# A change to a kernel

A Trainium2 kernel in Tile for eight cores. Each change is traced through the code before it is run; then its result is given, and at the end why.

## The inputs

From the reference program:

~~~python
kernel_name = 'mk_macaron_d1_jaxref_r8_df00b2'
~~~

The reference program's inputs, by name, type and shape, before any split over the cores:

~~~text
L0_attn_x: bfloat16 [4, 512, 128]
L0_attn_Wq: bfloat16 [128, 128]
L0_attn_Wk: bfloat16 [128, 128]
L0_attn_Wv: bfloat16 [128, 128]
L0_ffn_ln1_g: bfloat16 [128]
L0_ffn_ln1_b: bfloat16 [128]
L0_ffn_ln2_g: bfloat16 [128]
L0_ffn_ln2_b: bfloat16 [128]
L0_ffn_wq: bfloat16 [128, 128]
L0_ffn_bq: bfloat16 [128]
L0_ffn_wk: bfloat16 [128, 128]
L0_ffn_bk: bfloat16 [128]
L0_ffn_wv: bfloat16 [128, 128]
L0_ffn_bv: bfloat16 [128]
L0_ffn_wo: bfloat16 [128, 128]
L0_ffn_bo: bfloat16 [128]
L0_ffn_gate_w: bfloat16 [128, 8]
L0_ffn_gate_b: bfloat16 [8]
L0_ffn_w1: bfloat16 [8, 128, 512]
L0_ffn_b1: bfloat16 [8, 512]
L0_ffn_w2: bfloat16 [8, 512, 128]
L0_ffn_b2: bfloat16 [8, 128]
~~~

## The kernel

This version passes the check below. Parts that the changes do not touch are left out, as marked.

~~~python
import math
import concourse.bass as bass
from concourse import mybir
from concourse.libnrt import (
    TRN2_NUM_CORES_PER_NODE as NODE,
    PhysicalAddress,
    get_dma_mask_from_physical,
    logical_to_physical_core_id,
)
from concourse.kernels.custom_comms.operand import DstId, remote_transfer
F32 = mybir.dt.float32
F16 = mybir.dt.float16
BF = mybir.dt.bfloat16
I32 = mybir.dt.int32
U32 = mybir.dt.uint32
A = mybir.ActivationFunctionType
O = mybir.AluOpType
X = mybir.AxisListType.X
EPS = 1e-5
SH = 0.25
NEG = -30000.0
C1 = 35.0
RMAX, RMIN = 1e30, 1e-30
TINY = 1e-37
# ... lines 25 to 27 left out
NE = 8
E = mybir.EngineType
def input_shard_spec():
    return {}
def _arms(tc, engines):
    for arm in tc.SwitchCoreId(engines, n=2 * NODE):
        yield arm, arm.logical % 8
def _send(cc, arm, rank, sem, src, dst, n_eng):
    base = arm.logical - arm.logical % 8
    pd = logical_to_physical_core_id(base + rank, arm.node_id_4, trn_type="TRN2")
    m = get_dma_mask_from_physical(arm.pa.phys, pd)
    es = [e for e in range(16) if m >> e & 1][:n_eng]
    assert len(es) == n_eng
    pa = PhysicalAddress.from_phys(pd)
    cc.remote_dma_fused(
        [
            remote_transfer(
                dst_ids=[DstId(rid=pa.rid, pnc=pa.pnc)],
                dma_engine_mask=sum(1 << e for e in es),
                remote_sem=sem.sem,
                src=src,
                dst=dst,
            )
        ]
    )
QC = [0, 2]
PH = [[0, 1], [2, 3]]
class Kern:
    def __init__(self, tc, ins, out, cp, wp, ps_s, ps_m, ps_v):
        self.tc, self.nc, self.ins, self.out = tc, tc.nc, ins, out
        self.cp, self.wp, self.ps_s, self.ps_m, self.ps_v = cp, wp, ps_s, ps_m, ps_v
    def mps(self, shape, dt=F32):
        return self.ps_m.tile(shape, dt, tag="m", name="m")[:]
    def load(self):
        nc, tc, cp, ins = self.nc, self.tc, self.cp, self.ins
        p = lambda n: ins["L0_ffn_" + n]
        w = {n: cp.tile([128, 128], BF, name=n) for n in ("wk", "wq", "wv", "wo", "Wq", "Wk", "Wv")}
        self.w = w
        self.vb = cp.tile([128, 8], BF, name="vb")
        self.gw = cp.tile([128, 8], BF, name="gw")
        self.row = cp.tile([1, 128 + 8], BF, name="row")
        o = 0
        self.b1b = [cp.tile([128, 2048], BF, name=f"b1b{i}") for i in range(2)]
        self.b2n = cp.tile([8, 128], BF, name="b2n")
        self.bor, o = cp.tile([128, 128], BF, name="bor"), o + 128
        self.gbr = self.row[:, o : o + 8]
        self.w1 = [cp.tile([128, 4, 512], BF, name=f"w1{i}") for i in range(2)]
        self.w2 = cp.tile([128, 8, 4, 128], BF, name="w2")
# ... lines 76 to 78 left out
        S, G = nc.sync, nc.gpsimd
# ... lines 80 to 99 left out
        S.dma_start(out=self.gbr, in_=one(p("gate_b")[:]))
        S.dma_start(out=self.w2[:], in_=p("w2")[:, :, :].rearrange("e (p c) h -> p e c h", c=4))
        S.dma_start(out=self.b2n[:], in_=p("b2")[:, :])
        for n in ("Wq", "Wk", "Wv"):
            S.dma_start(out=w[n][:], in_=ins["L0_attn_" + n][:, :])
    def consts(self):
        nc, tc, cp = self.nc, self.tc, self.cp
        G, V = nc.gpsimd, nc.vector
        nc.scalar.preload_act_table_set("natural_log_exp_and_others")
        mk = cp.tile([128, 4, 4], F16, name="mk")
        G.memset(mk[:], 1.0)
        G.affine_select(out=mk[:], in_=mk[:], compare_op=O.is_ge, fill=0.0, base=0, pattern=[[-8, 4], [-32, 4]], channel_multiplier=1)
        G.affine_select(out=mk[:], in_=mk[:], compare_op=O.is_ge, fill=0.0, base=7, pattern=[[8, 4], [32, 4]], channel_multiplier=-1)
        self.ident = cp.tile([128, 128], F16, name="ident")
        G.memset(self.ident[:], 1.0)
        G.affine_select(out=self.ident[:], in_=self.ident[:], compare_op=O.is_equal, fill=0.0, base=0, pattern=[[-1, 128]], channel_multiplier=1)
        self.warm = cp.tile([128, 512], F16, name="warm")
        V.memset(self.warm[:], 0.0)
        self.eps = cp.tile([128, 2], F32, name="epst")
        V.memset(self.eps[:, 0:1], EPS)
        V.memset(self.eps[:, 1:2], EPS * EPS)
        self.mc1 = cp.tile([128, 1], F32, name="mc1")
        V.memset(self.mc1[:], -C1)
        self.mh2 = cp.tile([128, 4], F32, name="mh2")
        V.memset(self.mh2[:], -0.5)
        self.one1 = cp.tile([1, 128], F16, name="one1")
        V.memset(self.one1[:], 1.0)
        self.onesh = cp.tile([1, 128], F16, name="onesh")
        V.memset(self.onesh[:], 1.0 / (128.0 * SH))
        self.R = cp.tile([128, 68], F32, name="R")
        V.memset(self.R[:], 1.0)
        self.vaugp = [[cp.tile([128, 2, 8, 2, 9], F16, name=f"vaug{f}{c}") for c in range(2)] for f in range(2)]
        self.vaug = [[self.vaugp[f][c // 2][:, c % 2] for c in range(4)] for f in range(2)]
        self.vaug2p = [cp.tile([128, 2, 129], F16, name=f"vaug2{c}") for c in range(2)]
# ... lines 134 to 136 left out
        self.vec = cp.tile([128, 6], F32, name="vec")
        self.g1, self.b1, self.g2, self.b2, self.bq, self.bv = (self.vec[:, i : i + 1] for i in range(6))
        self.M = cp.tile([128, 16, 128], F16, name="M")
        self.mk = mk
    def masks(self, gs):
        for g in gs:
            self.nc.vector.tensor_copy(self.M[:, 4 * g : 4 * g + 4, :], self.mk[:, :, g].unsqueeze(2).to_broadcast([128, 4, 128]))
    def consts1(self):
        G = self.nc.gpsimd
        self.nc.vector.tensor_copy(self.vec[:, 0:2], self.vb[:, 0:2])
        G.tensor_copy(self.vec[:, 4:5], self.vb[:, 4:5])
    def consts2(self):
        nc, tc, cp = self.nc, self.tc, self.cp
        G, V = nc.gpsimd, nc.vector
        G.tensor_copy(self.vec[:, 2:4], self.vb[:, 2:4])
        self.identb = cp.tile([128, 128], BF, name="identb")
        G.tensor_copy(self.identb[:], self.ident[:])
        self.iot = cp.tile([128, 8], F32, name="iot")
        G.iota(self.iot[:], pattern=[[1, 8]], base=0, channel_multiplier=0, allow_small_or_imprecise_dtypes=True)
        self.mask0 = cp.tile([128, 2, 2, 128], F16, name="mask0")
        G.memset(self.mask0[:], 0.0)
        for i in range(2):
            G.affine_select(out=self.mask0[:, i, i, :], in_=self.mask0[:, i, i, :], compare_op=O.is_ge, fill=NEG, base=0, pattern=[[1, 128]], channel_multiplier=-1)
        for arm, r in _arms(tc, [mybir.EngineType.Pool]):
            h = r & 1
            G.memset(self.mask0[:, 0, 1, :], NEG if h else 0.0)
            G.memset(self.mask0[:, 1, 0, :], 0.0 if h else NEG)
        for c in range(4):
            G.memset(self.vaug2[c], 1.0)
            G.memset(self.vaug[1][c], 1.0)
    def fold_ln2(self):
        cp, nc = self.cp, self.nc
        d = cp.tile([128, 1], F32, name="dcol")
        nc.gpsimd.tensor_scalar(d[:], self.b2, 1.0 / SH, None, op0=O.mult)
        nc.gpsimd.tensor_tensor(d[:], d[:], self.g2, op=O.subtract)
        nc.gpsimd.tensor_scalar(d[:], d[:], 1.0 / 128.0, None, op0=O.mult)
        self.D = cp.tile([128, 128], F16, name="Dm")
        nc.gpsimd.tensor_scalar(self.D[:], self.ident[:], self.g2, d[:], op0=O.mult, op1=O.add)
    def fill(self, k):
        for _ in range(k):
            self.nc.tensor.matmul(self.spare, lhsT=self.warm[:, 0:128], rhs=self.warm[:, 0:128], start=False, stop=False, skip_group_check=True)
    def warm_up(self, k, last=False):
        for i in range(k):
            n = 512 if last and i == k - 1 else 160
            self.nc.tensor.matmul(self.Vb[:, 0:n], lhsT=self.warm[:, 0:128], rhs=self.warm[:, 0:n], start=True, stop=True, skip_group_check=True)
    def prep_attn2(self):
        nc, cp = self.nc, self.cp
        t = self.mps([128, 2, 128], BF)
        nc.tensor.transpose(t[:, 0, :], self.w["Wq"][:], self.identb[:])
        nc.tensor.transpose(t[:, 1, :], self.w["Wk"][:], self.identb[:])
        wt = cp.tile([128, 2, 128], BF, name="wqkT")
        nc.vector.tensor_copy(wt[:], t[:])
        yield
        a = self.mps([128, 128])
        nc.tensor.matmul(a[:], lhsT=wt[:, 0, :], rhs=wt[:, 1, :], start=True, stop=True)
        self.A2 = cp.tile([128, 128], F16, name="A2")
        nc.vector.tensor_scalar(self.A2[:], a[:], ISQ128, None, op0=O.mult)
    def prep_out(self):
        nc, cp = self.nc, self.cp
        b = self.mps([128, 128])
        nc.tensor.matmul(b[:], lhsT=self.vb[:, 5:6].to_broadcast([128, 128]), rhs=self.w["wo"][:], start=True, stop=True)
        self.bo2 = cp.tile([128, 128], F32, name="bo2")
        nc.vector.tensor_tensor(self.bo2[:], b[:], self.bor[:], op=O.add)
    def prep_moe(self):
        nc, cp = self.nc, self.cp
        self.W1 = [cp.tile([128, 512], F16, name=f"W1s{e}") for e in range(8)]
        self.GW = cp.tile([128, 8], F16, name="GWs")
        for e in range(8):
            c = self.mps([128, 512])
            nc.tensor.matmul(c[:], lhsT=self.D[:], rhs=self.w1[e // 4][:, e % 4, :], start=True, stop=True)
            nc.vector.scalar_tensor_tensor(self.W1[e][:], self.b1b[e // 4][:, e % 4 * 512 : e % 4 * 512 + 512], 1.0 / (128.0 * SH), c[:], op0=O.mult, op1=O.add)
            yield
            if e == 4:
# ... lines 210 to 217 left out
        yield
        self.a2 = self.prep_attn2()
        next(self.a2)
        yield
    def stats(self, mv, src, n=128):
        nc = self.nc
        st = self.wp.tile([128, 6], F32, tag="st", name="st", bufs=6)
        nc.vector.bn_stats(st[0:n], src)
        nc.vector.bn_aggr(mv, st[0:n])
    def rstd(self, out, var, n=128, k=1, double=False, act=True):
        nc = self.nc
        l = self.wp.tile([128, 4], F32, tag="ln", name="ln", bufs=8)[0:n, 0:k]
        if act:
            bias = self.eps[0:n, 1:2] if double else self.eps[0:n, 0:1]
            nc.scalar.activation(l, var, A.Ln, scale=1.0 + EPS if double else 1.0, bias=bias)
            nc.scalar.activation(out, l, A.Exp, scale=-0.5)
        else:
            if double:
                nc.vector.tensor_scalar(l, var, 1.0 + EPS, EPS * EPS, op0=O.mult, op1=O.add)
            else:
                nc.vector.tensor_scalar(l, var, EPS, None, op0=O.add)
            nc.gpsimd.tensor_tensor(out, l, self.mh2[0:n, 0:k], op=O.pow)
    def new_ffn(self, f, xs, qc, tag=""):
        cp = self.cp
        s = type("S", (), {})()
        s.f, s.xs, s.qc = f, xs, qc
        s.kTp = [cp.tile([128, 2, 128], F16, name=f"kT{tag}{f}{c}") for c in range(2)]
        s.kT = [s.kTp[c // 2][:, c % 2] for c in range(4)]
        s.Q = [cp.tile([128, 16, 128], F16, name=f"Q{tag}{f}{t}") for t in range(len(qc))]
        s.h0 = [cp.tile([128, 128], F32, name=f"h0{tag}{f}{t}") for t in range(len(qc))]
        s.tag = tag
        s.st, s.sums, s.ready = {}, {}, set()
        return s
    def front_mv(self, s, cs):
        k = len(cs)
        s.var = getattr(s, "var", {})
        mv = self.cp.tile([128, k, 2], F32, name=f"mvf{s.tag}{s.f}{cs[0]}")
        r = self.cp.tile([128, k], F32, name=f"rf{s.tag}{s.f}{cs[0]}")
        r0 = self.cp.tile([128, k], F32, name=f"r0f{s.tag}{s.f}{cs[0]}")
        for i, c in enumerate(cs):
            self.stats(mv[:, i, :], s.xs[c])
            s.var[c] = mv[:, i, 1:2]
            s.st[c] = (mv[:, i, 0:1], r[:, i : i + 1], r0[:, i : i + 1])
        s.sums[cs[0]] = mv, r, r0
    def front_rstd(self, s, cs, act):
        k = len(cs)
        mv, r, r0 = s.sums[cs[0]]
        self.rstd(r[:], mv[:, :, 1], k=k, double=True, act=act)
        self.rstd(r0[:], mv[:, :, 1], k=k, act=act)
    def front_stats(self, s, cs, act):
        self.front_mv(s, cs)
        self.front_rstd(s, cs, act)
    def front(self, s, c, act, between=None):
        nc, wp = self.nc, self.wp
        s.ready.add(c)
        x = s.xs[c]
        mu, r1, r0 = s.st[c]
        xn = wp.tile([128, 128], F16, tag="xnf", name="xnf", bufs=4)
        nc.vector.tensor_scalar(xn[:], x, mu, r1, op0=O.subtract, op1=O.mult)
        tp = self.mps([128, 128], F16)
        nc.tensor.transpose(tp[:], xn[:], self.ident[:])
        if between:
            between()
        hnT = wp.tile([128, 128], F16, tag="hnT", name="hnT", bufs=3)
        if act:
            nc.scalar.activation(hnT[:], tp[:], A.Identity, scale=self.g1, bias=self.b1)
        else:
            nc.vector.tensor_scalar(hnT[:], tp[:], self.g1, self.b1, op0=O.mult, op1=O.add)
        qt = s.qc.index(c) if c in s.qc else None
        n = 128 if qt is not None else 0
        kq = self.mps([128, 2, 128])
        if n:
# ... lines 290 to 293 left out
        if n:
            qb = wp.tile([128, 128], F16, tag="qb", name="qb")
            nc.vector.tensor_scalar(qb[:], kq[:, 0, 0:n], self.bq, ISQ8, op0=O.add, op1=O.mult)
        if act:
            nc.scalar.copy(s.kT[c], kq[:, 1, :])
        else:
            nc.vector.tensor_copy(s.kT[c], kq[:, 1, :])
        if n:
# ... lines 302 to 305 left out
        if n:
            nc.gpsimd.tensor_scalar(s.h0[qt][:], x[0:n], mu[0:n], r0[0:n], op0=O.subtract, op1=O.mult)
            self.plus_bo(s, qt)
        if n:
            self.heads(s, qt, qb, (2, 3))
    def scores(self, s, qt, c, gp):
        nc = self.nc
        S = self.ps_s.tile([128, 2, 512], F32, tag="S", name="S")
        for gg in range(2):
            h = 4 * (2 * gp + gg)
            nc.tensor.matmul(S[:, gg, :], lhsT=s.kT[c], rhs=s.Q[qt][:, h : h + 4, :].rearrange("p j q -> p (j q)"), start=True, stop=True)
        return S
    def exp(self, S):
        P = self.wp.tile([128, 8, 128], BF, tag="P", name="P", bufs=6)
        self.nc.scalar.activation(P[:].rearrange("p h q -> p (h q)"), S[:].rearrange("p g q -> p (g q)"), A.Exp, bias=self.mc1[:])
        return P
    def weigh(self, s, qt, c, gp, P):
        nc = self.nc
        va = self.vaug[s.f][c].rearrange("p a h e -> p a (h e)")
        for i in range(8):
            pr, hp = 4 * gp + i // 2, i % 2
            nc.tensor.matmul(self.pv[qt][:, pr, 9 * hp : 9 * hp + 9], lhsT=P[:, i, :], rhs=va[:, pr, 8 * hp : 8 * hp + 9], start=False, stop=False, skip_group_check=True)
    def stream(self, s, order, streams):
        S = []
        rest = list(order)
        def ahead(n):
            while len(S) < n and rest and rest[0][1] in s.ready:
                S.append(self.scores(s, *rest.pop(0)))
        if self.ahead:
            S, rest = self.ahead, rest[len(self.ahead) :]
        for i, st in enumerate(order):
            P = self.exp(S.pop(0))
            ahead(2)
            self.weigh(s, *st, P)
            streams(i)
            ahead(2)
    def tail(self, s, qt, dst):
        for _ in self.chain(s, qt, True):
            pass
        C = self.ch
        self.first_acc(C)
        C.acc = self.add_b2(self.mhT(C.g), C.acc)
        for e in range(8):
            m = self.mps([128, 4, 128])
            self.mid(m, e, C.xsT)
            C.acc = self.combine(e, self.down(e, self.relu(m, False))[:], C.g, C.acc, dst)
    def chain(self, s, qt, act):
        nc, wp = self.nc, self.wp
        pv = self.pv[qt % 2]
        c0 = s.f * 32 + qt % 2 * 16
        rec = self.R[:, c0 : c0 + 16].rearrange("p (a h) -> p a h", h=2)
        nc.vector.reciprocal(rec, pv[:, :, 8:10])
        on = wp.tile([128, 8, 2, 8], F16, tag="on", name="on")
        nc.vector.tensor_tensor(on[:], pv.rearrange("p a (h e) -> p a h e", h=2)[:, :, :, 0:8], rec.unsqueeze(3).to_broadcast([128, 8, 2, 8]), op=O.mult)
        yield
        tp = self.mps([128, 128], F16)
        nc.tensor.transpose(tp[:], on[:].rearrange("p a h d -> p (a h d)"), self.ident[:])
        oT = wp.tile([128, 128], F16, tag="oT", name="oT")
        nc.vector.tensor_copy(oT[:], tp[:])
        yield
        pr = self.mps([128, 128])
        nc.tensor.matmul(pr[:], lhsT=oT[:], rhs=self.w["wo"][:], start=True, stop=True)
        xff = wp.tile([128, 128], F32, tag="xff", name="xff")
        nc.vector.tensor_tensor(xff[:], pr[:], s.h0[qt][:], op=O.add)
        mv = wp.tile([128, 2], F32, tag="mv2", name="mv2")
        self.stats(mv[:], xff[:])
        r2 = wp.tile([128, 1], F32, tag="r2", name="r2")
        self.rstd(r2[:], mv[:, 1:2], act=act)
        yield
        xn2 = wp.tile([128, 128], F16, tag="xn2", name="xn2")
        nc.vector.tensor_scalar(xn2[:], xff[:], mv[:, 0:1], r2[:], op0=O.subtract, op1=O.mult)
        yield
        tp2 = self.mps([128, 128], F16)
        nc.tensor.transpose(tp2[:], xn2[:], self.ident[:])
        xsT = wp.tile([128, 128], F16, tag="xsT", name="xsT")
        nc.vector.tensor_scalar(xsT[:], tp2[:], SH, None, op0=O.add)
        yield
        g = self.onehot(self.gate(xsT))
        self.ch = type("C", (), dict(xsT=xsT, g=g, s=s, qt=qt, xff=xff))
    def first_acc(self, C):
        C.acc = self.base(C.s, C.qt, C.xff)[:]
    def new_pair(self):
        return self.ps_s.tile([128, 2, 4, 128], F32, tag="S", name="S")
    def head_experts(self, dst):
        C = self.ch
        yield
        C.m = {e: self.mps([128, 4, 128]) for e in range(2)}
        for e in range(2):
            self.mid(C.m[e], e, C.xsT)
        C.r0 = self.relu(C.m[0], False)
        self.first_acc(C)
        yield
        self.both(C, 2)
        yield
    def both(self, C, e):
        t = self.new_pair()
        for i in range(2):
            C.m[e + i] = t[:, i]
            self.mid(t[:, i], e + i, C.xsT)
    def down_over(self, C, e, mr):
        for c in range(4):
            self.nc.tensor.matmul(C.m[e][:, 0, :], lhsT=mr[:, c, :], rhs=self.w2[:, e, c, :], start=(c == 0), stop=(c == 3))
    def add(self, C, e, dst):
        C.acc = self.combine(e, C.m[e][:, 0, :], C.g, C.acc, dst)
    def together(self, C, s, dst, hooks=()):
        ch = self.chain(s, 1, True)
        go = lambda: next(ch, None)
        R = {0: C.r0}
        relu = lambda e, act=True: R.update({e: self.relu(C.m[e], act)})
        down = lambda e: self.down_over(C, e, R[e])
        add = lambda e: self.add(C, e, dst)
        add_y = lambda e: self.add_y(C, e, dst)
        go()
        for h in hooks[:1]:
            h()
        relu(1)
        down(0)
        self.both(C, 4)
        add(0)
        relu(2)
        relu(3)
        go()
        relu(4)
        relu(5)
        down(1)
        add(1)
        go()
        self.downs(C, 2, R)
        mhT = self.mhT(C.g)
        self.both(C, 6)
        relu(6)
        self.downs(C, 4, R)
        self.adds(C, 2, dst)
        go()
        relu(7)
        self.fill(4)
        add_y(4)
        go()
        add_y(5)
        if s.f == 0:
            self.nc.vector.memset(self.V, TINY)
        go()
        for h in hooks[1:]:
            h()
        N = self.ch
        N.m = {}
        self.both(N, 0)
        C.acc = self.add_b2(mhT, C.acc)
        self.both(N, 2)
        self.downs(C, 6, R)
        self.adds(C, 6, dst)
        self.first_acc(N)
        return N
    def downs(self, C, e, R):
        y = self.mps([128, 2, 128])
        for i in range(2):
            for c in range(4):
                self.nc.tensor.matmul(y[:, i, :], lhsT=R[e + i][:, c, :], rhs=self.w2[:, e + i, c, :], start=(c == 0), stop=(c == 3))
        C.y = {**getattr(C, "y", {}), e: y}
    def add_y(self, C, e, dst):
        C.acc = self.combine(e, C.y[e & 6][:, e & 1, :], C.g, C.acc, dst)
    def adds(self, C, e, dst):
        for i in range(2):
            self.add_y(C, e + i, dst)
    def mid(self, m, e, xsT):
        for c in range(4):
            self.nc.tensor.matmul(m[:, c, :], lhsT=self.W1[e][:, c::4], rhs=xsT[:], start=True, stop=True)
    def gate(self, xsT):
        lg = self.mps([128, 8])
        self.nc.tensor.matmul(lg[:], lhsT=xsT[:], rhs=self.GW[:], start=True, stop=True)
        return lg
    def onehot(self, lg):
        nc, wp = self.nc, self.wp
        lgs = wp.tile([128, 8], F32, tag="lgs", name="lgs")
        nc.vector.tensor_copy(lgs[:], lg)
        mx = wp.tile([128, 8], F32, tag="mx", name="mx")
        nc.vector.max(mx[:], lgs[:])
        ix = wp.tile([128, 8], U32, tag="ix", name="ix")
        nc.vector.max_index(ix[:], mx[:], lgs[:])
        ixf = wp.tile([128, 1], F32, tag="ixf", name="ixf")
        nc.gpsimd.tensor_copy(ixf[:], ix[:, 0:1])
        mh = wp.tile([128, 8], F32, tag="mh", name="mh")
        nc.gpsimd.tensor_scalar(mh[:], self.iot[:], ixf[:], 0.5, op0=O.is_equal, op1=O.mult)
        mh16 = wp.tile([128, 8], F16, tag="mh16", name="mh16")
        nc.gpsimd.tensor_copy(mh16[:], mh[:])
        return mh, mh16
    def base(self, s, qt, xff):
        base = self.wp.tile([128, 128], F32, tag="base", name="base")
        self.nc.vector.scalar_tensor_tensor(base[:], xff[:], 0.5, s.xs[s.qc[qt]], op0=O.mult, op1=O.add)
        return base
    def relu(self, m, on_act):
        mr = self.wp.tile([128, 4, 128], F16, tag="mr", name="mr", bufs=6)
        if on_act:
            self.nc.scalar.activation(mr[:], m, A.Relu)
        else:
            self.nc.vector.tensor_scalar(mr[:], m, 0.0, None, op0=O.max)
        return mr
    def down(self, e, mr):
        y = self.mps([128, 128])
        for c in range(4):
            self.nc.tensor.matmul(y[:], lhsT=mr[:, c, :], rhs=self.w2[:, e, c, :], start=(c == 0), stop=(c == 3))
        return y
    def combine(self, e, y, g, acc, dst):
        nxt = dst if e == 7 else self.wp.tile([128, 128], F32, tag="acc", name="acc", bufs=4)[:]
        self.nc.vector.scalar_tensor_tensor(nxt, y, g[0][:, e : e + 1], acc, op0=O.mult, op1=O.add)
        return nxt
    def mhT(self, g):
        mt = self.mps([8, 128], F16)
        self.nc.tensor.transpose(mt[:], g[1][:], self.ident[:])
        mhT = self.wp.tile([8, 128], F16, tag="mhT", name="mhT")
        self.nc.vector.tensor_copy(mhT[:], mt[:])
        return mhT
    def add_b2(self, mhT, acc):
        bs = self.mps([128, 128])
        self.nc.tensor.matmul(bs[:], lhsT=mhT[:], rhs=self.b2n[:], start=True, stop=True)
        a2 = self.wp.tile([128, 128], F32, tag="acc", name="acc", bufs=4)
        self.nc.vector.tensor_tensor(a2[:], bs[:], acc, op=O.add)
        return a2[:]
    def moe(self, C, dst, on_dve=()):
        R = {}
        def relus(e):
            for i in range(2):
                R[e + i] = self.relu(C.m[e + i], e not in on_dve)
        relus(0)
        relus(2)
        mhT = self.mhT(C.g)
        self.both(C, 4)
        self.downs(C, 0, R)
        yield
        self.adds(C, 0, dst)
        relus(4)
        self.both(C, 6)
        relus(6)
        C.acc = self.add_b2(mhT, C.acc)
        self.downs(C, 2, R)
        yield
        self.adds(C, 2, dst)
        self.downs(C, 4, R)
        yield
        self.add_y(C, 4, dst)
        self.downs(C, 6, R)
        yield
        self.add_y(C, 5, dst)
        yield
        self.adds(C, 6, dst)
    def sps(self, shape, dt=F32):
        t = self.ps_s.tile([128, 2, 512], F32, tag="S", name="S")
        n = math.prod(shape[1:])
        return (t[:, 0, 0:n] if dt == F32 else t[:, 0, 0 : n // 2].bitcast(dt)).rearrange("p (a b) -> p a b", a=shape[1])
    def attn2_x(self, ph, ps):
        nc, wp = self.nc, self.wp
        cs = PH[ph]
        mv = wp.tile([128, 2, 2], F32, tag="mv1", name="mv1")
        r = wp.tile([128, 2], F32, tag="r1", name="r1")
        for i, c in enumerate(cs):
            self.stats(mv[:, i, :], self.x1[c][:])
        self.rstd(r[:], mv[:, :, 1], k=2)
        tp = ps([128, 2, 128], F16)
        for i, c in enumerate(cs):
            xn = wp.tile([128, 128], F16, tag="xnf", name="xnf", bufs=4)
            nc.vector.tensor_scalar(xn[:], self.x1[c][:], mv[:, i, 0:1], r[:, i : i + 1], op0=O.subtract, op1=O.mult)
            nc.tensor.transpose(tp[:, i, :], xn[:], self.ident[:])
        nc.vector.tensor_copy(self.xTp[ph][:], tp)
    def attn2(self, ph, ps, wait):
        nc, wp = self.nc, self.wp
        cs = PH[ph]
        mv = wp.tile([128, 2, 2], F32, tag="mv1", name="mv1")
        r = wp.tile([128, 2], F32, tag="r1", name="r1")
        self.stats(mv[:, 0, :], self.x1[cs[0]][:])
        wait()
        yield
        self.stats(mv[:, 1, :], self.x1[cs[1]][:])
        self.rstd(r[:], mv[:, :, 1], k=2)
        yield
        xns = []
        for i, c in enumerate(cs):
            xn = wp.tile([128, 128], F16, tag="xnf", name="xnf", bufs=4)
            nc.vector.tensor_scalar(xn[:], self.x1[c][:], mv[:, i, 0:1], r[:, i : i + 1], op0=O.subtract, op1=O.mult)
            xns.append(xn)
        yield
        tp = ps([128, 2, 128], F16)
        for i in range(2):
            nc.tensor.transpose(tp[:, i, :], xns[i][:], self.ident[:])
        (nc.scalar.copy if ph else nc.vector.tensor_copy)(self.xTp[ph][:], tp)
        if ph == 0:
            S = [self.sps([128, 2, 256])]
        else:
            t = self.ps_s.tile([128, 2, 512], F32, tag="S", name="S")
            S = [t[:, i, :].rearrange("p (a b) -> p a b", a=2) for i in range(2)]
# ... lines 595 to 599 left out
        GT = wp.tile([128, 256], F16, tag="GT", name="GT")
# ... lines 601 to 605 left out
        P = wp.tile([128, 4, 256], BF, tag="P2", name="P2")
        for kp, Sp in zip(PH[: ph + 1], S):
            for i, k in enumerate(kp):
                nc.tensor.matmul(Sp[:, i, :], lhsT=self.xT[k], rhs=GT[:], start=Sp is not S[-1], stop=True, skip_group_check=True)
        (nc.scalar.copy if ph else nc.vector.tensor_copy)(self.vaug2p[ph][:, :, 0:128], v)
        yield
        nc.scalar.activation(P[:, 0 : 2 * ph + 2, :], S[0] if ph == 0 else t[:].rearrange("p c (a b) -> p (c a) b", a=2), A.Exp)
        yield
        o = self.mps([128, 2, 129])
# ... lines 615 to 619 left out
        for i, c in enumerate(cs):
            nc.vector.scalar_tensor_tensor(self.x2[c][:], o[:, i, 0:128], rec[:, i : i + 1], self.x1[c][:], op0=O.mult, op1=O.add)
        yield
    def front2(self, s, ph, act, act_k):
        nc, wp = self.nc, self.wp
# ... lines 625 to 634 left out
        h = wp.tile([128, 2, 128], F16, tag="hnTp", name="hnTp")
        if act:
            nc.scalar.activation(h[:], tp[:], A.Identity, scale=self.g1, bias=self.b1)
        else:
            nc.vector.tensor_scalar(h[:], tp[:], self.g1, self.b1, op0=O.mult, op1=O.add)
        yield
        yield from self.front_rest(s, ph, h, act_k)
    def norm(self, s, c):
        x = s.xs[c]
        mu, r1, r0 = s.st[c]
        xn = self.wp.tile([128, 128], F16, tag="xnf", name="xnf", bufs=4)
        self.nc.vector.tensor_scalar(xn[:], x, mu, r1, op0=O.subtract, op1=O.mult)
        return xn
    def first(self, s, qt):
        c = s.qc[qt]
        mu, r1, r0 = s.st[c]
        l = self.wp.tile([128, 1], F32, tag="l0", name="l0")
        self.nc.gpsimd.tensor_scalar(l[:], s.var[c], EPS, None, op0=O.add)
        self.nc.gpsimd.tensor_tensor(r0, l[:], self.mh2[:, 0:1], op=O.pow)
        self.nc.gpsimd.tensor_scalar(s.h0[qt][:], s.xs[c], mu, r0, op0=O.subtract, op1=O.mult)
    def plus_bo(self, s, qt):
        self.nc.gpsimd.tensor_tensor(s.h0[qt][:], s.h0[qt][:], self.bo2[:], op=O.add)
    def start(self, s, order):
        nc, wp = self.nc, self.wp
        V, T, S = nc.vector, nc.tensor, nc.scalar
# ... lines 660 to 670 left out
        h0 = wp.tile([128, 128], F16, tag="hnT", name="hnT", bufs=3)
# ... lines 672 to 680 left out
        qb = wp.tile([128, 128], F16, tag="qb", name="qb")
        V.tensor_scalar(qb[:], kq[1][:], self.bq, ISQ8, op0=O.add, op1=O.mult)
        tp = self.mps([128, 128], F16)
        T.transpose(tp[:], xn[:], self.ident[:])
        self.warm_up(3, True)
        h1 = wp.tile([128, 128], F16, tag="hnT", name="hnT", bufs=3)
# ... lines 687 to 694 left out
        self.ahead.append(self.scores(s, *order[1]))
        V.memset(self.V, TINY)
        xn = [self.norm(s, c) for c in (2, 3)]
        v = self.mps([128, 2, 128])
# ... lines 699 to 703 left out
        h = wp.tile([128, 2, 128], F16, tag="hnTp", name="hnTp")
        V.tensor_scalar(h[:], tp[:], self.g1, self.b1, op0=O.mult, op1=O.add)
        self.values(s, 0, v)
        self.rest = h
# ... lines 708 to 711 left out
    def values(self, s, ph, v, act=False):
        va = self.vaugp[s.f][ph][:].rearrange("p c a h e -> p (c a h) e")
        copy = self.nc.scalar.copy if act else self.nc.vector.tensor_copy
        copy(va[:, :, 0:8], v[:].rearrange("p c (a d) -> p (c a) d", d=8))
    def front_rest(self, s, ph, h, act):
        nc, wp = self.nc, self.wp
        qt = s.qc.index(PH[ph][0])
# ... lines 719 to 722 left out
        if act:
            nc.scalar.copy(s.kTp[ph][:], k)
        else:
            nc.vector.tensor_copy(s.kTp[ph][:], k)
        s.ready.update(PH[ph])
        qb = wp.tile([128, 128], F16, tag="qb", name="qb")
        nc.vector.tensor_scalar(qb[:], q[:], self.bq, ISQ8, op0=O.add, op1=O.mult)
        yield
        self.heads(s, qt, qb, (0, 1))
# ... lines 732 to 736 left out
        if qt == 0:
            yield
        else:
            self.heads(s, qt, qb, (2, 3))
        self.values(s, ph, v, act)
# ... lines 742 to 745 left out
    def heads(self, s, qt, qb, gs, pool=False):
        for g in gs:
            hs = slice(4 * g, 4 * g + 4)
            eng = self.nc.vector if (qt == 0 or s.tag) and not pool else self.nc.gpsimd
            eng.tensor_tensor(s.Q[qt][:, hs, :], qb[:].unsqueeze(1).to_broadcast([128, 4, 128]), self.M[:, hs, :], op=O.mult)
    def forward(self):
        nc, tc, cp = self.nc, self.tc, self.cp
        self.x1 = [cp.tile([128, 128], F32, name=f"x1{c}") for c in range(4)]
        self.x2 = [cp.tile([128, 128], F32, name=f"x2{c}") for c in range(4)]
        self.xTp = [cp.tile([128, 2, 128], F16, name=f"xT{c}") for c in range(2)]
        self.xT = [self.xTp[c // 2][:, c % 2] for c in range(4)]
        res = [cp.tile([128, 128], BF, name=f"res{t}") for t in range(2)]
        allr = [cp.tile([128, 8, 128], BF, name=f"allr{t}") for t in range(2)]
        bad = cp.tile([1, 1], F32, name="bad")
        allf = cp.tile([1, 8], F32, name="allf")
        self.xb = [cp.tile([128, 128], BF, name=f"xb{i}") for i in range(4)]
        x1 = self.x1
        xdst = [x1[1][:], x1[3][:]]
        self.Vb = self.ps_v.tile([128, 512], F32, name="V")
        self.V = self.Vb[:, 0:320].rearrange("p (t n) -> p t n", t=2)
        self.spare = self.Vb[:, 384:512]
        self.pv = [self.V[:, i, :].rearrange("p (a e) -> p a e", e=20) for i in range(2)]
        with tc.collective(replica_groups=[list(range(8))], shared_outs=xdst + [a[:] for a in allr] + [allf[:]], sems=5) as cc:
            def send1(qt):
                for arm, r in _arms(tc, [mybir.EngineType.Pool]):
                    _send(cc, arm, r ^ 1, cc.sems[qt], x1[QC[qt]][:], xdst[qt], 16)
            def flag_part():
                hi = cp.tile([128, 68], F32, name="f_hi")
                lo = cp.tile([128, 68], F32, name="f_lo")
                nc.gpsimd.tensor_scalar(hi[:], self.R[:], RMAX, None, op0=O.is_gt)
                nc.gpsimd.tensor_scalar(lo[:], self.R[:], RMIN, None, op0=O.is_lt)
                nc.gpsimd.tensor_tensor(hi[:], hi[:], lo[:], op=O.add)
                self.f_hi, self.f_lo = hi, lo
            def send_flag():
                hi, lo = self.f_hi, self.f_lo
                nc.vector.tensor_reduce(lo[:, 0:1], hi[:], axis=X, op=O.max)
                nc.gpsimd.tensor_reduce(bad[:], lo[:, 0:1], axis=mybir.AxisListType.XYZWC, op=O.max)
                for arm, r in _arms(tc, [mybir.EngineType.Pool]):
                    _send(cc, arm, 0, cc.sems[4], bad[:], allf[:, r : r + 1], 1)
            flag = cp.tile([1, 1], I32, name="flag")
            self.flag = flag
            def take_flags():
                for arm, r in _arms(tc, [mybir.EngineType.Pool]):
                    if r == 0:
                        cc.wait_inc(cc.sems[4], 8, acquire=[allf[:]])
                        nc.gpsimd.tensor_reduce(flag[:], allf[:], axis=mybir.AxisListType.XYZWC, op=O.max)
                    else:
                        nc.gpsimd.memset(flag[:], 0)
            def send2(qt):
                for arm, r in _arms(tc, [mybir.EngineType.Pool]):
                    _send(cc, arm, 0, cc.sems[2 + qt], res[qt][:], allr[qt][:, r, :], NE)
# ... lines 797 to 799 left out
            def wait1(qt):
                cc.wait_inc(cc.sems[qt], 16, acquire=[xdst[qt]])
            def chain_prep():
                for g in (self.front_rest(s1, 1, self.rest, False), self.prep_moe()):
                    yield from g
            def queue(*items):
                def run(i):
                    for at, g in items:
                        if i >= at:
                            next(g, None)
                return run
            def fills():
                for _ in range(2):
                    self.fill(3)
                    yield
            def then(*gens):
                for g in gens:
                    yield from g()
            order = [(t, c, gp) for t in range(2) for c in range(4) for gp in range(2)]
            ALL = {E.DVE, E.Activation, E.PE, E.Pool, E.SP}
            with tc.manual_schedule(engines=ALL):
                self.consts()
                self.load()
                self.warm_up(25)
                self.masks([0])
                self.start(s1, order)
            X1 = x1[QC[0]][:]
            MAN = {E.DVE, E.Activation, E.PE, E.Pool}
            with tc.manual_schedule(engines=MAN):
                self.stream(s1, order, queue((7, then(lambda: self.chain(s1, 0, False), lambda: self.head_experts(X1))), (0, chain_prep())))
                C1 = self.together(self.ch, s1, X1, (lambda: None, lambda: next(self.a2, None)))
            send1(0)
            with tc.manual_schedule(engines=MAN):
                a0 = self.attn2(0, self.mps, lambda: wait1(0))
                moe = self.moe(C1, x1[QC[1]][:])
                a1 = self.attn2(1, self.sps, lambda: wait1(1))
                f0 = self.front2(s2, 0, False, True)
                f1 = self.front2(s2, 1, False, False)
                def go(*gens):
                    for g in gens:
                        next(g, None)
                go(moe, a0, moe, a0, moe, moe, a0, moe, a0, moe, a0, a0)
                self.fill(8)
            send1(1)
            with tc.manual_schedule(engines=MAN):
                go(a0, a1)
                self.fill(8)
                go(a1, a0)
                self.fill(12)
                go(a1)
                self.fill(2)
                go(a1, f0)
                self.fill(8)
                go(a1, f0)
                self.fill(8)
                go(a1, a1, f0)
                self.fill(6)
                go(f0, f0, f0, a1)
                self.ahead = [self.scores(s2, *o) for o in order[:2]]
                self.stream(
                    s2,
                    order,
                    queue((0, f1), (0, f1), (0, f1), (0, fills()), (7, then(lambda: self.chain(s2, 0, False), lambda: self.head_experts(res[0][:])))),
                )
                C2 = self.together(self.ch, s2, res[0][:], (flag_part, send_flag))
            send2(0)
            with tc.manual_schedule(engines={E.PE, E.DVE, E.Activation, E.Pool}):
                moe = self.moe(C2, res[1][:])
                next(moe)
                take_flags()
                for _ in moe:
                    pass
            send2(1)
            for arm, r in _arms(tc, [mybir.EngineType.Pool, mybir.EngineType.SP]):
                if r == 0:
# ... lines 875 to 882 left out
    def safe_softmax(self, S, nk, m0, P):
        nc, wp = self.nc, self.wp
        m = wp.tile([128, 2], F32, tag="sm", name="sm")
        nc.vector.tensor_reduce(m[:, 0:m0], S, axis=X, op=O.max)
        n = wp.tile([128, 2], F32, tag="sn", name="sn")
        nc.vector.tensor_scalar(n[:, 0:m0], m[:, 0:m0], -1.0, None, op0=O.mult)
        for i in range(m0):
            nc.scalar.activation(P[:, i, :], S[:, i, :], A.Exp, bias=n[:, i : i + 1])
    def safe_T(self, P, nk):
        nc, wp = self.nc, self.wp
        t = self.mps([128, 4, 128], F16)
        for c in range(nk):
            nc.tensor.transpose(t[:, c, :], P[:, c * 128 : c * 128 + 128], self.ident[:])
        T = wp.tile([128, 4, 128], F16, tag="sT", name="sT")
        nc.vector.tensor_copy(T[:, 0:nk, :], t[:, 0:nk, :])
        return T
    def safe_ffn(self, s, dst, after):
        nc, wp = self.nc, self.wp
# ... lines 901 to 903 left out
        for qt in range(4):
            pv = self.pv[qt % 2]
            nc.vector.memset(self.V[:, qt % 2, :], 0.0)
            for pr in range(8):
                S = self.ps_s.tile([128, 2, 512], F32, tag="S", name="S")
# ... lines 909 to 911 left out
                P = wp.tile([128, 2, 512], F16, tag="sP", name="sP")
                self.safe_softmax(S[:], 512, 2, P)
                for hp in range(2):
                    T = self.safe_T(P[:, hp, :], 4)
                    for c in range(4):
                        va = self.vaug[s.f][c].rearrange("p a h e -> p a (h e)")
                        nc.tensor.matmul(pv[:, pr, 9 * hp : 9 * hp + 9], lhsT=T[:, c, :], rhs=va[:, pr, 8 * hp : 8 * hp + 9], start=False, stop=False, skip_group_check=True)
            self.tail(s, qt, dst(qt))
            after(qt)
    def safe(self):
        nc, tc, cp, wp = self.nc, self.tc, self.cp, self.wp
# ... lines 923 to 925 left out
        with tc.If(v != 0):
            mask = cp.tile([128, 128], F32, name="smask")
            nc.gpsimd.memset(mask[:], 0.0)
            nc.gpsimd.affine_select(out=mask[:], in_=mask[:], compare_op=O.is_ge, fill=NEG, base=0, pattern=[[-1, 128]], channel_multiplier=1)
            xs = [cp.tile([128, 128], BF, name=f"sx{c}") for c in rows]
            s1 = self.new_ffn(0, [t[:] for t in xs], rows, "s")
            s2 = self.new_ffn(1, [t[:] for t in self.x2], rows, "s")
            with tc.For_i(0, 4, 1) as b:
                for c in rows:
                    nc.sync.dma_start(out=xs[c][:], in_=xd[bass.ds(b, 1), c * 128 : c * 128 + 128, :].rearrange("b p f -> p (b f)"))
                self.safe_ffn(s1, lambda qt: self.x1[qt][:], lambda qt: None)
                for ph in range(2):
                    self.attn2_x(ph, self.mps)
                for c in rows:
# ... lines 940 to 944 left out
                    GT = wp.tile([128, 128], F16, tag="sG", name="sG")
                    nc.vector.tensor_copy(GT[:], g[:])
                    S = self.ps_s.tile([128, 2, 512], F32, tag="S", name="S")
                    for k in range(c + 1):
                        nc.tensor.matmul(S[:, 0, k * 128 : k * 128 + 128], lhsT=GT[:], rhs=self.xT[k], start=True, stop=True)
                    diag = S[:, 0, c * 128 : c * 128 + 128]
                    nc.vector.tensor_tensor(diag, diag, mask[:], op=O.add)
                    nk = 128 * (c + 1)
                    P = wp.tile([128, 2, 512], F16, tag="sP", name="sP")
                    self.safe_softmax(S[:, 0:1, 0:nk], nk, 1, P[:, 0:1, 0:nk])
                    T = self.safe_T(P[:, 0, :], c + 1)
# ... lines 956 to 958 left out
                    rec = wp.tile([128, 1], F32, tag="srec", name="srec")
                    nc.vector.reciprocal(rec[:], o[:, 128:129])
                    nc.vector.scalar_tensor_tensor(self.x2[c][:], o[:, 0:128], rec[:], self.x1[c][:], op0=O.mult, op1=O.add)
                ro = [wp.tile([128, 128], BF, tag="sro", name="sro", bufs=4) for _ in rows]
                self.safe_ffn(
# ... lines 964 to 967 left out
def kernel(tc, ins, outs):
    nc = tc.nc
    PS = bass.MemoryType.PSUM
    with (
        tc.tile_pool(name="cp", bufs=1) as cp,
        tc.tile_pool(name="wp", bufs=2) as wp,
        tc.tile_pool(name="ps_s", bufs=2, space=PS) as ps_s,
        tc.tile_pool(name="ps_m", bufs=3, space=PS) as ps_m,
        tc.tile_pool(name="ps_v", bufs=1, space=PS) as ps_v,
# ... lines 977 to 981 left out
~~~

## The check

Each version is built for the chip and then run in the instruction-level simulator with its race detector on. The run must end, and the outputs must be finite and agree with the reference within bounds. A version can fail by a data race, a semaphore race, a deadlock, NaN or inf, wrong values, a read of memory that it has not written, or a refusal by the build. The simulator fills memory that was never written with NaN and refuses most reads of bytes that still belong to an earlier tile. Tile gives a tile its slot at its first write; tiles of one tag take their slots in the order in which the code first writes them, while other ready work may be reordered; a deadlock over slots is found when the kernel is built. The race detector takes semaphore waits and drains, with what follows from them, as order. Queue order serves between TensorE's matmuls and transposes, except in the row-tile case below; on another engine it does not order a compute instruction's write after an earlier compute instruction's read, whatever the distance. It also counts as data races, when nothing orders them, two engines on one PSUM bank and 32-partition quadrant, reads included; two matmuls from different row tiles of one tiling mode into one bank and quadrant; and two Pool instructions in which different Q7 cores both read or both write the same 16 partitions, the cores being counted from each operand's start partition. A wait on an engine's compute instruction covers its earlier compute instructions. Most reads of SBUF or PSUM bytes last written under another tensor's name are refused, padding included.

## Change 1, to the kernel above

~~~diff
--- before.py
+++ after.py
@@ -344,7 +344,7 @@
             pass
         C = self.ch
         self.first_acc(C)
-        C.acc = self.add_b2(self.mhT(C.g), C.acc)
+        C.acc = self.add_b2(self.mhT(C.g), C.base)
         for e in range(8):
             m = self.mps([128, 4, 128])
             self.mid(m, e, C.xsT)
@@ -383,7 +383,8 @@
         g = self.onehot(self.gate(xsT))
         self.ch = type("C", (), dict(xsT=xsT, g=g, s=s, qt=qt, xff=xff))
     def first_acc(self, C):
-        C.acc = self.base(C.s, C.qt, C.xff)[:]
+        C.base = self.base(C.s, C.qt, C.xff)[:]
+        C.acc = None
     def new_pair(self):
         return self.ps_s.tile([128, 2, 4, 128], F32, tag="S", name="S")
     def head_experts(self, dst):
@@ -438,24 +439,41 @@
         self.adds(C, 2, dst)
         go()
         relu(7)
-        self.fill(4)
+        Y = [self.Vb[:, i * 128 : i * 128 + 128] for i in range(3)]
+        self.b2_rows(mhT, Y[0])
+        self.down_to(Y[1], 6, R[6])
         add_y(4)
         go()
         add_y(5)
-        if s.f == 0:
-            self.nc.vector.memset(self.V, TINY)
+        C.b2 = self.add_base(C, Y[0])
         go()
+        C.b2 = self.combine(6, Y[1], C.g, C.b2, None)
         for h in hooks[1:]:
             h()
         N = self.ch
         N.m = {}
         self.both(N, 0)
-        C.acc = self.add_b2(mhT, C.acc)
+        self.join(C)
+        self.down_to(Y[2], 7, R[7])
         self.both(N, 2)
-        self.downs(C, 6, R)
-        self.adds(C, 6, dst)
+        C.acc = self.combine(7, Y[2], C.g, C.acc, dst)
+        if s.f == 0:
+            self.nc.vector.memset(self.V, TINY)
         self.first_acc(N)
         return N
+    def down_to(self, y, e, mr):
+        for c in range(4):
+            self.nc.tensor.matmul(y, lhsT=mr[:, c, :], rhs=self.w2[:, e, c, :], start=(c == 0), stop=(c == 3))
+    def b2_rows(self, mhT, y):
+        self.nc.tensor.matmul(y, lhsT=mhT[:], rhs=self.b2n[:], start=True, stop=True)
+    def add_base(self, C, bs):
+        a = self.wp.tile([128, 128], F32, tag="acc", name="acc", bufs=6)
+        self.nc.vector.tensor_tensor(a[:], bs, C.base, op=O.add)
+        return a[:]
+    def join(self, C):
+        a = self.wp.tile([128, 128], F32, tag="acc", name="acc", bufs=6)
+        self.nc.vector.tensor_tensor(a[:], C.b2, C.acc, op=O.add)
+        C.acc = a[:]
     def downs(self, C, e, R):
         y = self.mps([128, 2, 128])
         for i in range(2):
@@ -506,8 +524,11 @@
             self.nc.tensor.matmul(y[:], lhsT=mr[:, c, :], rhs=self.w2[:, e, c, :], start=(c == 0), stop=(c == 3))
         return y
     def combine(self, e, y, g, acc, dst):
-        nxt = dst if e == 7 else self.wp.tile([128, 128], F32, tag="acc", name="acc", bufs=4)[:]
-        self.nc.vector.scalar_tensor_tensor(nxt, y, g[0][:, e : e + 1], acc, op0=O.mult, op1=O.add)
+        nxt = dst if e == 7 else self.wp.tile([128, 128], F32, tag="acc", name="acc", bufs=6)[:]
+        if acc is None:
+            self.nc.vector.tensor_scalar(nxt, y, g[0][:, e : e + 1], None, op0=O.mult)
+        else:
+            self.nc.vector.scalar_tensor_tensor(nxt, y, g[0][:, e : e + 1], acc, op0=O.mult, op1=O.add)
         return nxt
     def mhT(self, g):
         mt = self.mps([8, 128], F16)
@@ -518,36 +539,53 @@
     def add_b2(self, mhT, acc):
         bs = self.mps([128, 128])
         self.nc.tensor.matmul(bs[:], lhsT=mhT[:], rhs=self.b2n[:], start=True, stop=True)
-        a2 = self.wp.tile([128, 128], F32, tag="acc", name="acc", bufs=4)
+        a2 = self.wp.tile([128, 128], F32, tag="acc", name="acc", bufs=6)
         self.nc.vector.tensor_tensor(a2[:], bs[:], acc, op=O.add)
         return a2[:]
     def moe(self, C, dst, on_dve=()):
-        R = {}
-        def relus(e):
-            for i in range(2):
-                R[e + i] = self.relu(C.m[e + i], e not in on_dve)
-        relus(0)
-        relus(2)
+        R, Y = {}, {}
+        def relu(*es):
+            for e in es:
+                R[e] = self.relu(C.m[e], e not in on_dve)
+        def down(e):
+            Y[e] = self.mps([128, 128])
+            self.down_to(Y[e][:], e, R[e])
+        def add(e):
+            C.acc = self.combine(e, Y[e][:], C.g, C.acc, dst)
+        def add_b(e):
+            C.b2 = self.combine(e, Y[e][:], C.g, C.b2, None)
+        relu(0, 1, 2, 3)
+        down(0)
+        add(0)
+        self.both(C, 4)
+        down(1)
+        add(1)
         mhT = self.mhT(C.g)
-        self.both(C, 4)
-        self.downs(C, 0, R)
-        yield
-        self.adds(C, 0, dst)
-        relus(4)
+        yield
+        relu(4, 5)
+        down(2)
+        add(2)
         self.both(C, 6)
-        relus(6)
-        C.acc = self.add_b2(mhT, C.acc)
-        self.downs(C, 2, R)
-        yield
-        self.adds(C, 2, dst)
-        self.downs(C, 4, R)
-        yield
-        self.add_y(C, 4, dst)
-        self.downs(C, 6, R)
-        yield
-        self.add_y(C, 5, dst)
-        yield
-        self.adds(C, 6, dst)
+        relu(6, 7)
+        yield
+        bs = self.mps([128, 128])
+        self.b2_rows(mhT, bs[:])
+        down(3)
+        C.b2 = self.add_base(C, bs[:])
+        add_b(3)
+        yield
+        down(4)
+        add(4)
+        yield
+        down(5)
+        add_b(5)
+        yield
+        down(6)
+        add(6)
+        self.join(C)
+        yield
+        down(7)
+        add(7)
     def sps(self, shape, dt=F32):
         t = self.ps_s.tile([128, 2, 512], F32, tag="S", name="S")
         n = math.prod(shape[1:])
@@ -838,7 +876,7 @@
                 def go(*gens):
                     for g in gens:
                         next(g, None)
-                go(moe, a0, moe, a0, moe, moe, a0, moe, a0, moe, a0, a0)
+                go(moe, a0, moe, moe, a0, moe, moe, a0, moe, moe, a0, a0, a0)
                 self.fill(8)
             send1(1)
             with tc.manual_schedule(engines=MAN):
~~~

### Trace

1. Hunks in order.
- `tail`: `add_b2` takes `C.base` in place of `C.acc`.
- `first_acc`: stores the base tile under `C.base` and sets `C.acc = None`.
- `together`: `fill(4)`, the `add_b2` call, `downs(C, 6, R)` and `adds(C, 6, dst)` go. Three 128-column slices of `self.Vb` take the b2 rows, expert 6 and expert 7. The TINY memset moves to the end.
- New helpers: `down_to`, `b2_rows`, `add_base`, `join`.
- `combine`: tag "acc" bufs 4 to 6, with a `tensor_scalar` form when acc is None. `add_b2`: bufs 6.
- `moe`: one "m" tile per expert, two partial sums, seven segments.
- The `go(...)` line interleaves moe and a0 differently.

2. Does `together` overwrite live attention sums? `pv[0]` is Vb columns 0–159 and `pv[1]` is 160–319. `chain(s, 0)` reads `pv[0]` in its first segment, during `stream`. The first `go()` in `together` issues the `reciprocal` and the `on` multiply, which are the only reads of `pv[1]`. Y[0] (0–127), Y[1] (128–255) and Y[2] (256–383) are written after `relu(7)`, after all `weigh` calls and both chain reads. `spare` is 384–511, so it is disjoint. All are views of one tile, so Tile has the WAR edges from the DVE reads to the PE writes.

3. Do the start flags damage each other? By the Trainium skill's PSUM page, a first matmul clears the bits of its whole bank over the quadrants written, data untouched.
- Y[0] is a single finished matmul. Bits afterwards: 0–127 only.
- Y[1], c=0, clears those and sets 128–255; c=1..3 add there. No other Vb matmul sits between them, since `fill(4)` was removed. Y[0]'s data stays readable.
- Y[2], c=0, clears again, when Y[1] is complete; c=1..3 add on 256–383.
Every group is closed before the next opens, so each sum is right.

4. What do those cleared bits do to the second FFN, whose `weigh` uses `start=False` throughout? After the first `together`, bits are set in 256–383 only, and V holds TINY. The first `weigh` matmul at each `pr, hp` writes `9*hp : 9*hp+9` of a 20-wide block. On clear columns (0–255) it overwrites TINY; on set columns (256–319) it adds to TINY. Later c values add in both cases, because the first write sets the bits on its columns.
- The (pr, hp) column ranges are disjoint: 0–8 and 9–17 of each block. Block pr=4 of `pv[1]`, columns 240–259, straddles 256, but the rule is per column, so each column is still right.
- Reads use 0–7, 8–9 and 10–17, so columns 18–19 are never read.
The difference is 1e-37 missing from some sums. A denominator of exactly zero would now give inf, but that needs every key's exp to vanish. Such rows already gave a reciprocal near 1e37, beyond RMAX, the fallback's case.
In the safe path V is memset to 0.0, and overwrite and add-onto-zero agree.

5. The `fill` matmuls after the change: `start=False` on `spare`, whose bits are now clear. The first overwrites with zero products, the later ones add zero products, and nobody reads `spare`. The removed `fill(4)` carried no data.

6. Is there a PE/DVE collision on the Vb bank? `add_base` reads Y[0] after Y[1]'s matmuls in program order; Y[2]'s matmuls follow `combine(6, Y[1], ...)`; the memset follows `combine(7, Y[2], ...)`. Vb is one tensor, and Tile serialises two engines on one bank within a tensor. `mhT` has K=8 beside K=128 matmuls in this bank. Those are different tiling modes, and K=8 at partition 0 is the only row tile of its mode written there; the check names two row tiles of one mode.

7. Can these waits close a cycle in `together`? PE: Y[0], Y[1], chain tp2, gate, hook, both(N,0), Y[2], both(N,2). DVE: add_y(4), xsT, add_y(5), add_base, lgs and onehot, combine 6, hook, join, combine 7, memset, base.
- Y[2] waits for combine 6, which needs Y[1] and, by DVE order, the gate. Both precede Y[2] on PE.
- join needs only DVE results; combine 7 needs Y[2], before both(N,2).
- both(N,0) and both(N,2) take the S slots of both(4) and both(6), freed by ACT relus 4–7, issued earlier.
No edge points backwards.

8. "m" slots, 3. In `together`: m0, m1, tp, pr, y2, mt, y4, tp2, lg. Each tile's third predecessor has its last reader earlier in code: tp2's is y2, read in `adds(C, 2)`, and lg's is mt, read in `mhT`. The first hook's `a` has y4 as its third predecessor, last read in add_y(5). In `moe` each Y, mt and bs is read within its own segment; in segment 3 bs and Y[3] coexist, two of three. The a0 segments between moe segments are its first three, which allocate no "m" tile; segment 4, where `tp = ps(...)` stands, runs after moe ends.

9. "mr", 6 slots: in `moe` R6 takes R0's slot after `down(0)` and R7 takes R1's after `down(1)`, both earlier on PE. S: both(4) waits relu 0,1; both(6) waits relu 2,3; these are issued first on ACT. All close.

10. "acc", 6 slots. In `together`: adds 0–5 are tiles 1–6, add_base 7, combine 6 is 8, join 9. Tile 6 is read at join, before its slot could return at tile 12. In `moe`: add0, add1, add2, base, b3, add4, b5, add6, join; the longest gap is three tiles. "base", 2 slots: N's base is the second; the next belongs to s2's `head_experts`, after moe's `add_base` read it. Growth is 1 KiB per partition, small.

11. Is every term counted once? `together`: acc holds 0–5, b2 holds base, b2 rows and 6, join adds them, then 7 into dst. `moe`: acc 0, 1, 2, 4, 6; b2 base, rows, 3, 5; join; 7. `tail`: base and rows, then 0–7. `first_acc` precedes each None-form `combine(0)`, through `head_experts` or the end of `together`. Only e == 7 uses `dst`, so passing None for 3, 5, 6 is harmless.

12. Segment counts. `moe` has six yields, so seven nexts; the `go` line has moe seven times, so dst `x1[2]` is written before `send1(1)`. a0 appears six times, as before. The chain still gets six `go()` calls for its five yields.

13. Operand legality: `add_base` and the combines have one PSUM input each; `join` has two SBUF inputs starting at partition 0; `tensor_scalar` takes a [P,1] F32 pointer scalar. The new matmuls omit `skip_group_check`, but each begins with start and ends with stop, as `downs` does twice in one bank. How earlier skipped matmuls with `stop=False` in Vb are tracked is not printed, and the Trainium skill does not say.

14. Left-out lines of `attn2`, `start` and `front_rest` are not guessed at; no traced step depends on them.

15. Weighing: no fault was found. The riskiest new access is the start matmuls in Vb clearing the bits that `weigh` had relied on. It closes because each `pv` column is first overwritten and then added to, through disjoint `9 * hp : 9 * hp + 9` ranges, with TINY negligible. The remaining risk is the group check on Vb. The forecast is that the version will pass.

Verdict before the run: it passes the check (chance of passing: 84 in 100).

### Result

The version passed the check.

## Why change 1 passed

A near version read memory that it had not written, or went out of bounds:

~~~text
concourse.bass_interp.WorkerFailure: Worker process crashed during simulation: 1 (exit code 1)
Worker 1 raised RuntimeError: Attempt to read data for sbuf tensor x12_111 (id: 8) accessed memory that's uninitialized
~~~

From that version to this one:

~~~diff
--- before.py
+++ after.py
@@ -877,5 +877,5 @@
                     for g in gens:
                         next(g, None)
-                go(moe, a0, moe, a0, moe, moe, a0, moe, a0, moe, a0, a0)
+                go(moe, a0, moe, moe, a0, moe, moe, a0, moe, moe, a0, a0, a0)
                 self.fill(8)
             send1(1)
~~~

The place most easily broken is the hand-counted schedule of the rewritten `moe`. It now has six `yield`s, so seven `next` calls are needed before its last segment, `down(7)` and `add(7)`, is issued. Only that segment's `combine` with `e == 7` writes `dst`, which is `x1[QC[1]]`, that is `x1[2]`. The line `go(moe, a0, moe, moe, a0, moe, moe, a0, moe, moe, a0, a0, a0)` names `moe` seven times, so `x1[2]` is written before `send1(1)` reads it.

The near version kept the old line, which names `moe` six times and `a0` six times. Its generator stops after `join`. Nothing resumes it, because `moe` is later rebound to `self.moe(C2, res[1][:])`. The message names `x12_111`, which fits the tile named `f"x1{c}"` with c = 2. The message does not name the reading instruction: the transfer in `send1(1)` reads `x1[2]`, and so does the first segment of `attn2(1, ...)` through `self.stats(mv[:, 0, :], self.x1[cs[0]][:])`. The count of `a0` is six in both lines, so only the seventh `moe` supplies the missing write.

The rule comes from the code and the message: a generator with six yields needs seven calls to finish, and most reads of never-written SBUF are refused. The `Vb` reuse also ran clean in the simulator; on a chip it is not run.

The trace in hindsight. Step 12 decided it: six yields, seven `moe` calls, six `a0` calls, `x1[2]` written before `send1(1)`. That count is exactly where the near version failed, although the closing step ranked the `Vb` start matmuls as the riskiest access.

Step 8 says "The first hook's `a`"; `a` comes from the second hook, `lambda: next(self.a2, None)`, run by `for h in hooks[1:]`. That a slot is free for it stands. Step 15 says that "each `pv` column is first overwritten and then added to"; by step 4 that holds for columns 0–255 only, and on columns 256–319, whose bits Y[2] left set, the first `weigh` adds to TINY. The sums are right either way.

Step 13's doubt about the group check on `Vb` is settled: the version ran in the simulator. Step 14 correctly set aside the left-out lines of `attn2`, `start` and `front_rest`.

To carry over. When a change splits a generator into more segments and its steps are called by hand, count its yields plus one against the calls before the first reader of what its last segment writes.
